# How the Vector engine's separated waits are carried: a scratch column and a small memset in the wait helper

A Trainium2 kernel in raw Bass, reviewed for correctness before it was run.

## The reference

~~~python
import numpy as np
import jax
import jax.numpy as jnp
def _softmax(x, axis=-1):
    return jax.nn.softmax(x, axis=axis)
def _gelu(x):
    return jax.nn.gelu(x, approximate=True)
def _silu(x):
    return jax.nn.silu(x)
def _sigmoid(x):
    return jax.nn.sigmoid(x)
def _layernorm(x, axis=-1, eps=1e-05):
    m = jnp.mean(x, axis=axis, keepdims=True)
    v = jnp.var(x, axis=axis, keepdims=True)
    return (x - m) / jnp.sqrt(v + eps)
def _scatter_add(tgt, idx, src, axis=0):
    return tgt.at[idx].add(src)
def _segment_sum(src, seg, n):
    return jax.ops.segment_sum(src, seg, n)
kernel_name = 'mk_macaron_d1_jaxref_r8_1f5bc4'
def setup_inputs(seed: int=0):
    np.random.seed(seed)
    _w = jnp.asarray
    def _L0_attn_setup():
        import jax, jax.numpy as jnp
        import numpy as np
        FP32_EPS = 1.1920929e-07
        def rms_norm(x):
            return x * jax.lax.rsqrt(jnp.mean(x * x, axis=-1, keepdims=True) + FP32_EPS)
        key = jax.random.key(seed)
        k1, k2, k3, k4 = jax.random.split(key, 4)
        n_embd, n_qkv = (128, 128)
        B, T = (4, 1024)
        def casted_init(k, out_f, in_f):
            s = 3.0 ** 0.5 * in_f ** (-0.5)
            return jax.random.uniform(k, (out_f, in_f), jnp.float32, -s, s)
        return {'x': jax.random.normal(k1, (B, T, n_embd), jnp.float32), 'w_qkv': casted_init(k2, 3 * n_qkv, n_embd), 'w_swiglu': casted_init(k3, 2 * n_embd, n_qkv), 'w_out': casted_init(k4, n_embd, n_embd)}
    _L0_attn_in = _L0_attn_setup()
    def _L0_ffn_setup():
        import jax, jax.numpy as jnp
        import numpy as np
        NUM_KEYS = 128
        TOP_K = 8
        NUM_HEADS = 4
        key = jax.random.key(seed)
        ks = jax.random.split(key, 8)
        b, t, d = (1, 256, 128)
        inter = 256
        E, h, ret = (2048, NUM_HEADS, 64)
        s = 0.02
        return {'hidden_states': jax.random.normal(ks[0], (b, t, d), jnp.float32), 'w_queries': jax.random.normal(ks[1], (h * ret, d), jnp.float32) * s, 'keys': jax.random.normal(ks[2], (h, NUM_KEYS, 2, ret // 2), jnp.float32) * s, 'down_embed': jax.random.normal(ks[3], (E, d), jnp.float32) * s, 'up_embed': jax.random.normal(ks[4], (E, d), jnp.float32) * s, 'w_gate': jax.random.normal(ks[5], (inter, d), jnp.float32) * s, 'w_up': jax.random.normal(ks[6], (inter, d), jnp.float32) * s, 'w_down': jax.random.normal(ks[7], (d, inter), jnp.float32) * s}
    _L0_ffn_in = _L0_ffn_setup()
    _d = {'L0_attn_x': _L0_attn_in['x'], 'L0_attn_w_qkv': _L0_attn_in['w_qkv'], 'L0_attn_w_swiglu': _L0_attn_in['w_swiglu'], 'L0_attn_w_out': _L0_attn_in['w_out'], 'L0_ffn_w_queries': _L0_ffn_in['w_queries'], 'L0_ffn_keys': _L0_ffn_in['keys'], 'L0_ffn_down_embed': _L0_ffn_in['down_embed'], 'L0_ffn_up_embed': _L0_ffn_in['up_embed'], 'L0_ffn_w_gate': _L0_ffn_in['w_gate'], 'L0_ffn_w_up': _L0_ffn_in['w_up'], 'L0_ffn_w_down': _L0_ffn_in['w_down']}
    _x0 = _d['L0_attn_x']
    _d['L0_attn_x'] = jax.random.normal(jax.random.fold_in(jax.random.key(seed), 1), (8, 1024, 128), dtype=_x0.dtype)
    del _x0
    return _d
def reference(L0_attn_x, L0_attn_w_qkv, L0_attn_w_swiglu, L0_attn_w_out, L0_ffn_w_queries, L0_ffn_keys, L0_ffn_down_embed, L0_ffn_up_embed, L0_ffn_w_gate, L0_ffn_w_up, L0_ffn_w_down):
    def _L0_attn_ref(x, w_qkv, w_swiglu, w_out):
        import jax, jax.numpy as jnp
        import numpy as np
        FP32_EPS = 1.1920929e-07
        def rms_norm(x):
            return x * jax.lax.rsqrt(jnp.mean(x * x, axis=-1, keepdims=True) + FP32_EPS)
        qkv = jnp.einsum('btd,ed->bte', rms_norm(x), w_qkv)
        q, k, v = jnp.split(qkv, 3, axis=-1)
        q = rms_norm(q)
        k = rms_norm(k)
        w = jnp.exp(k)
        kv = w * v
        w = jnp.cumsum(w, axis=1)
        kv = jnp.cumsum(kv, axis=1)
        y = kv / (w + 1e-06)
        y = jax.nn.sigmoid(q) * y
        uv = jnp.einsum('bte,fe->btf', y, w_swiglu)
        u, g = jnp.split(uv, 2, axis=-1)
        return x + jnp.einsum('btd,ed->bte', u * jax.nn.silu(g), w_out)
    def _L0_ffn_ref(hidden_states, w_queries, keys, down_embed, up_embed, w_gate, w_up, w_down):
        import jax, jax.numpy as jnp
        import numpy as np
        NUM_KEYS = 128
        TOP_K = 8
        NUM_HEADS = 4
        b, t, d = hidden_states.shape
        h, nk, _, n = keys.shape
        k = TOP_K
        q = (hidden_states @ w_queries.T).reshape(b, t, 2, h, n)
        sim = jnp.einsum('btphn,hkpn->pbthk', q, keys)
        sx, ix = jax.lax.top_k(sim[0], k)
        sy, iy = jax.lax.top_k(sim[1], k)
        all_scores = (sx[..., :, None] + sy[..., None, :]).reshape(b, t, h, k * k)
        all_idx = (ix[..., :, None] * nk + iy[..., None, :]).reshape(b, t, h, k * k)
        scores, pos = jax.lax.top_k(all_scores, k)
        indices = jnp.take_along_axis(all_idx, pos, axis=-1)
        de = down_embed[indices]
        ue = up_embed[indices]
        ew = jnp.einsum('btd,bthkd->bthk', hidden_states, de)
        ew = jax.nn.silu(ew) * jax.nn.softmax(scores, axis=-1)
        experts_states = jnp.einsum('bthk,bthkd->btd', ew, ue)
        mlp = jax.nn.silu(hidden_states @ w_gate.T) * (hidden_states @ w_up.T) @ w_down.T
        return mlp + experts_states
    x = L0_attn_x
    x = x + 0.5 * _L0_ffn_ref(_layernorm(x, axis=-1), L0_ffn_w_queries, L0_ffn_keys, L0_ffn_down_embed, L0_ffn_up_embed, L0_ffn_w_gate, L0_ffn_w_up, L0_ffn_w_down)
    x = x + _L0_attn_ref(_layernorm(x, axis=-1), L0_attn_w_qkv, L0_attn_w_swiglu, L0_attn_w_out)
    x = x + 0.5 * _L0_ffn_ref(_layernorm(x, axis=-1), L0_ffn_w_queries, L0_ffn_keys, L0_ffn_down_embed, L0_ffn_up_embed, L0_ffn_w_gate, L0_ffn_w_up, L0_ffn_w_down)
    return x
_drawn_inputs = setup_inputs
def setup_inputs(seed=0):
    import zlib
    import numpy as np
    out = dict(_drawn_inputs(seed))
    spreads = {}
    factors = {'L0_attn_w_qkv': 5.587,
     'L0_attn_w_swiglu': 3.923,
     'L0_attn_w_out': 3.924,
     'L0_ffn_w_queries': 8.0,
     'L0_ffn_keys': 23.855,
     'L0_ffn_down_embed': 8.0,
     'L0_ffn_up_embed': 8.0,
     'L0_ffn_w_gate': 8.0,
     'L0_ffn_w_up': 8.0,
     'L0_ffn_w_down': 8.0}
    for name, (base, spread) in spreads.items():
        noise = np.random.default_rng([zlib.crc32(name.encode()), seed]).standard_normal(out[name].shape)
        drawn = base * np.exp(spread * noise) if base else spread * noise
        out[name] = jnp.asarray(drawn.astype(out[name].dtype))
    for name, factor in factors.items():
        out[name] = (out[name] * factor).astype(out[name].dtype)
    return out
~~~

## The kernel before

This version passed the check below.

Parts that the change does not touch are left out, as marked.

~~~python
from contextlib import ExitStack
import concourse.bass as bass
from concourse import mybir
F32 = mybir.dt.float32
F16 = mybir.dt.float16
U32 = mybir.dt.uint32
ALU = mybir.AluOpType
ACT = mybir.ActivationFunctionType
AX = mybir.AxisListType
P = 128
TPB = 4
H = 4
K = 8
NK = 128
NA = 16
Q = 4
GR = 32
SL = H * K
LN_EPS = 1e-5
RMS_EPS = 1.1920929e-07
CUM_EPS = 1e-6
def emit(nc, x, w_qkv_t, w_swiglu_t, w_out_t, w_queries, keys_t, down_t, up, w_gu_t, w_down_t, out):
    NT = x.shape[0] // P
    NB = NT // TPB
    x_dram = x.rearrange("(t p) d -> p t d", p=P)
    out_dram = out.rearrange("(t p) d -> p t d", p=P)
    with ExitStack() as ctx:
        def sb(name, shape, dt=F32):
            return ctx.enter_context(nc.sbuf_tensor(name, shape, dt))
        def psum(name, shape):
            return ctx.enter_context(nc.psum_tensor(name, shape, F32))
        def sem(name):
            return ctx.enter_context(nc.semaphore(name))
        x_all = sb("x_all", [P, NT, P])
        keyw = sb("keyw", [P, 2, 2 * H * NK], F16)
        down = sb("down", [P, 2, NA * P], F16)
        upw = sb("upw", [P, NA, P])
        wgu = sb("wgu", [P, 2, 512], F16)
        wdn = sb("wdn", [P, 2, P])
        w_qkv = sb("w_qkv", [P, 3 * P])
        w_sw = sb("w_sw", [P, 2 * P])
        w_o = sb("w_o", [P, P])
        iota_b = sb("iota_b", [P, P, GR], F16)
        iota_a = sb("iota_a", [P, NA, TPB * GR], F16)
        iota_k = sb("iota_k", [P, K])
        ident = sb("ident", [P, P])
        tri = sb("tri", [P, P])
        ones = sb("ones", [P, P])
        mhalf = sb("mhalf", [P, 8])
        xn = sb("xn", [P, TPB, P])
        x_t = sb("x_t", [P, TPB * P])
        xs = sb("xs", [P, 2, 2, TPB * P], F16)
        stats = sb("stats", [P, TPB, 6])
        mv = sb("mv", [P, TPB, 2])
        veps = sb("veps", [P, TPB])
        rstd = sb("rstd", [P, TPB])
        sim = sb("sim", [P, 2, 2 * H * NK])
        top = sb("top", [P, 2, TPB * H, K])
        idx = sb("idx", [P, 2, TPB * H, K], U32)
        idxf = sb("idxf", [P, 2, TPB * H, K])
        pair = sb("pair", [P, TPB * H, K, K])
        score = sb("score", [P, TPB * H, K])
        pos = sb("pos", [P, TPB * H, K], U32)
        rank = sb("rank", [P, 2, TPB * H, K], U32)
        pick = sb("pick", [P, 2, TPB * H, K, K])
        picked = sb("picked", [P, 2, TPB * H, K])
        ab = sb("ab", [P, 2, TPB * SL], F16)
        bclamp = sb("bclamp", [P, TPB * SL])
        wexp = sb("wexp", [P, TPB * H, K])
        wsum = sb("wsum", [P, TPB * H])
        a_t = sb("a_t", [P, TPB * GR], F16)
        b_t = sb("b_t", [P, 2, TPB * GR], F16)
        w_t = sb("w_t", [P, TPB * GR])
        w_hl = sb("w_hl", [P, 2, TPB * GR], F16)
        hot_a = sb("hot_a", [P, NA, TPB * GR], F16)
        vw = sb("vw", [P, 2, NA, TPB * GR], F16)
        vbd = sb("vbd", [P, 2, Q, NA, TPB * GR], F16)
        hot_b = sb("hot_b", [P, 2, P, GR], F16)
        sg = sb("sg", [P, 2, NA, P])
        act_g = sb("act_g", [P, 2, 2, TPB * P])
        act_u = sb("act_u", [P, 2, TPB * P])
        ve2 = sb("ve2", [P, 2, TPB])
        r12 = sb("r12", [P, 2, TPB])
        ssq = sb("ssq", [P, 2 * TPB])
        rqk = sb("rqk", [P, 2 * TPB])
        nrq = sb("nrq", [P, TPB])
        stream = psum("stream", [P, 2, 512])
        turned = psum("turned", [P, TPB * P])
        gate = psum("gate", [P, 2, 2, 512])
        acc = psum("acc", [P, TPB, P])
        w_early = sem("w_early")
        w_late = sem("w_late")
        whi = sem("whi")
        wsplit = sem("wsplit")
        pconst = sem("pconst")
        x_in0 = sem("x_in0")
        x_in1 = sem("x_in1")
        keyw_mm = sem("keyw_mm")
        stat_d = sem("stat_d")
        rstd_d = sem("rstd_d")
        xn_d = sem("xn_d")
        xt_d = sem("xt_d")
        xcp_d = sem("xcp_d")
        xlo_d = sem("xlo_d")
        sim_mm = sem("sim_mm")
        sim_out = sem("sim_out")
        dn_mm = sem("dn_mm")
        dn_out = sem("dn_out")
        mlp_mm = sem("mlp_mm")
        mlp_out = sem("mlp_out")
        mlp_d = sem("mlp_d")
        top_d = sem("top_d")
        tail_d = sem("tail_d")
        exp_d = sem("exp_d")
        pick_d = sem("pick_d")
        v_d = sem("v_d")
        vbd_in = sem("vbd_in")
        hot_d = sem("hot_d")
        g_mm = sem("g_mm")
        sg_d = sem("sg_d")
        up_mm = sem("up_mm")
        res_d = sem("res_d")
        out_d = sem("out_d")
        mstat_d = sem("mstat_d")
        r12_d = sem("r12_d")
        xm_d = sem("xm_d")
        z_d = sem("z_d")
        xs_d = sem("xs_d")
        zt_mm = sem("zt_mm")
        zt_out = sem("zt_out")
        qkv_mm = sem("qkv_mm")
        sq_d = sem("sq_d")
        ss_d = sem("ss_d")
        rqk_d = sem("rqk_d")
        nrq_d = sem("nrq_d")
        ek_d = sem("ek_d")
        eq_d = sem("eq_d")
        kv_d = sem("kv_d")
        prior_d = sem("prior_d")
        sum_mm = sem("sum_mm")
        y_d = sem("y_d")
        yt_mm = sem("yt_mm")
        yt_out = sem("yt_out")
        uv_mm = sem("uv_mm")
        silu_d = sem("silu_d")
        h_d = sem("h_d")
        ht_mm = sem("ht_mm")
        ht_out = sem("ht_out")
        o_mm = sem("o_mm")
        mix_d = sem("mix_d")
        block = ctx.enter_context(nc.Block())
        def wait(eng, s, value):
            if isinstance(value, int) and value <= 0:
                return
            eng.wait_ge(s, value)
        def wait_apart(dve, s, value):
            dve.wait_ge(pconst, N_CONST)
            wait(dve, s, value)
        def schedule(eng, phase, body):
            base = phase * NB
            first = min(2, NB) if NB >= 6 else NB
            for n in range(-2, first):
                body(base, base + n, n >= 0, 0 <= n + 1 < NB, n + 2 < NB, (base + n) % 2)
            if first < NB:
                with eng.Fori(first // 2, NB // 2 - 1) as pair_no:
                    n = eng.snap(pair_no * 2 + base)
                    body(base, n, True, True, True, 0)
                    body(base, n + 1, True, True, True, 1)
                body(base, base + NB - 2, True, True, False, 0)
                body(base, base + NB - 1, True, False, False, 1)
        down_stage = sg[:, 0, :, :].rearrange("p a t -> p (a t)")
        stage = sg[:, 1, :, :].rearrange("p a t -> p (a t)")
        query_stage = stage[:, 0:2 * P].rearrange("p (s d) -> p s d", s=2)
        keys_stage = stage[:, 2 * P:4 * P].rearrange("p (s k) -> p s k", s=2)
        gu_stage = stage[:, 4 * P:8 * P]
        key_ps = [gate[:, :, :, s * NK:(s + 1) * NK].rearrange("p b c k -> p c b k") for s in range(2)]
        N_EARLY = 4
        N_SPLIT = 4
        N_CONST = 8
        STEP_SHIFTED, STEP_PICK, TAIL = 35, 38, 54
        def flat(ap):
            return ap.rearrange("p t d -> p (t d)")
        z_buf = sim[:, 0, 0:512].rearrange("p (t d) -> p t d", t=TPB)
        z_t = sim[:, 0, 512:1024]
        e_q = sim[:, 1, 0:512].rearrange("p (t d) -> p t d", t=TPB)
        y_buf = sim[:, 1, 512:1024].rearrange("p (t d) -> p t d", t=TPB)
        spare = sg[:].rearrange("p b a t -> p (b a t)")
        squares = spare[:, 0:1024]
        wkv = spare[:, 1024:2048].rearrange("p (c t d) -> p c t d", c=2, t=TPB)
        prior = spare[:, 2048:3584].rearrange("p (n c d) -> p n c d", n=6, c=2)
        y_t = spare[:, 3584:4096]
        s_gate = act_g[:, 0, 0, :].rearrange("p (t d) -> p t d", t=TPB)
        h_t = act_g[:, 0, 1, :]
        banks = gate[:].rearrange("p h c f -> p (h c) f")
        qkv = [banks[:, c, :].rearrange("p (t d) -> p t d", t=TPB) for c in range(3)]
        u_ps = banks[:, 3, :].rearrange("p (t d) -> p t d", t=TPB)
        sums = [stream[:, c, :].rearrange("p (t d) -> p t d", t=TPB) for c in range(2)]
        def attention(eng, body):
            def one(i, odd):
                body(i, i + 2 < NB, 0 <= i + 1 < NB, 0 <= i < NB, 0 <= i - 1, odd)
            first = 2 if NB >= 6 else NB + 1
            for i in range(-2, first):
                one(i, i % 2)
            if first == 2:
                with eng.Fori(1, NB // 2 - 1) as row:
                    i = eng.snap(row * 2)
                    body(i, True, True, True, True, 0)
                    body(i + 1, True, True, True, True, 1)
                for i in range(NB - 2, NB + 1):
                    one(i, i % 2)
        def attention_pe(pe):
            pe.wait_ge(res_d, NB)
            def body(i, stat, a, b, c, odd):
                if c:
                    pe.wait_ge(yt_out, i)
                    wait(pe, mix_d, i - 1)
                    for dst, w in ((u_ps, 0), (acc, 1)):
                        for t in range(TPB):
                            mm = pe.matmul(dst[:, t, :], y_t[:, t * P:(t + 1) * P], w_sw[:, w * P:(w + 1) * P],
                                           start=True, stop=True)
                    mm.then_inc(uv_mm, 1)
                if b:
                    pe.wait_ge(kv_d, i + 1)
                    wait(pe, y_d, 3 * i)
                    if odd:
                        pe.wait_ge(prior_d, 3 * i + 3)
                    for t in range(TPB):
                        tile_no = TPB * odd + t
                        if not odd and t >= 2:
                            pe.wait_ge(prior_d, 3 * i + t - 1)
                        for ch in range(2):
                            mm = pe.matmul(sums[ch][:, t, :], tri[:], wkv[:, ch, t, :], start=True, stop=tile_no == 0)
                            if tile_no:
                                before = wkv[:, ch, 0, :] if tile_no == 1 else prior[:, tile_no - 2, ch, :]
                                mm = pe.matmul(sums[ch][:, t, :], ones[:], before, start=False, stop=True)
                    mm.then_inc(sum_mm, 1)
                if a:
                    pe.wait_ge(z_d, i + 2)
                    wait(pe, yt_out, i)
                    for t in range(TPB):
                        mm = pe.transpose(turned[:, t * P:(t + 1) * P], z_buf[:, t, :], ident[:])
                    mm.then_inc(zt_mm, 1)
                    pe.wait_ge(zt_out, i + 2)
                    for ch in range(3):
                        for t in range(TPB):
                            mm = pe.matmul(qkv[ch][:, t, :], z_t[:, t * P:(t + 1) * P],
                                           w_qkv[:, ch * P:(ch + 1) * P], start=True, stop=True)
                    mm.then_inc(qkv_mm, 1)
                if c:
                    pe.wait_ge(h_d, i)
                    for t in range(TPB):
                        mm = pe.transpose(turned[:, t * P:(t + 1) * P], s_gate[:, t, :], ident[:])
                    mm.then_inc(ht_mm, 1)
                    pe.wait_ge(ht_out, i)
                    for t in range(TPB):
                        mm = pe.matmul(acc[:, t, :], h_t[:, t * P:(t + 1) * P], w_o[:], start=True, stop=True)
                    mm.then_inc(o_mm, 1)
                if b:
                    pe.wait_ge(y_d, 3 * i + 3)
                    if a:
                        pe.wait_ge(zt_out, i + 2)
                    for t in range(TPB):
                        mm = pe.transpose(turned[:, t * P:(t + 1) * P], y_buf[:, t, :], ident[:])
                    mm.then_inc(yt_mm, 1)
            attention(pe, body)
        def attention_act(act):
            def body(i, stat, a, b, c, odd):
                if b:
                    act.wait_ge(rqk_d, i + 1)
                    act.wait_ge(nrq_d, i + 1)
                    wait(act, sum_mm, i)
                    wait(act, prior_d, 3 * i)
                    for t in range(TPB):
                        act.activation(wkv[:, 0, t, :], qkv[1][:, t, :], ACT.Exp, scale=rqk[:, TPB + t:TPB + t + 1]).then_inc(ek_d, 1)
                    wait(act, y_d, 3 * i)
                    for t in range(TPB):
                        act.activation(e_q[:, t, :], qkv[0][:, t, :], ACT.Exp, scale=nrq[:, t:t + 1]).then_inc(eq_d, 1)
                    act.wait_ge(eq_d, 5 * i + 4)
                    act.activation(flat(e_q), flat(e_q), ACT.Copy, bias=1.0).then_inc(eq_d, 1)
                if c:
                    act.wait_ge(uv_mm, i)
                    wait(act, ht_mm, i - 1)
                    act.activation(flat(s_gate), flat(acc[:]), ACT.Silu).then_inc(silu_d, 1)
                if a:
                    act.wait_ge(zt_mm, i + 2)
                    act.copy(z_t, turned[:]).then_inc(zt_out, 1)
                    act.wait_ge(qkv_mm, i + 2)
                    wait(act, ss_d, 2 * (i + 1))
                    act.activation(squares, banks[:, 0:2, :].rearrange("p c f -> p (c f)"), ACT.Square).then_inc(sq_d, 1)
                if c:
                    act.wait_ge(ht_mm, i)
                    act.copy(h_t, turned[:]).then_inc(ht_out, 1)
                if b:
                    act.wait_ge(yt_mm, i + 1)
                    act.copy(y_t, turned[:]).then_inc(yt_out, 1)
            act.wait_ge(res_d, NB)
            attention(act, body)
        def attention_pool(pool):
            def body(i, stat, a, b, c, odd):
                if b:
                    pool.wait_ge(kv_d, i + 1)
                    if odd:
                        wait(pool, sum_mm, i - 1)
                        for t in range(3):
                            if t:
                                pool.wait_ge(prior_d, 3 * i + t)
                            else:
                                pool.wait_ge(prior_d, 3 * i)
                            pool.tensor_tensor(prior[:, 3 + t], prior[:, 2 + t], wkv[:, :, t, :], ALU.add).then_inc(prior_d, 1)
                    else:
                        wait(pool, sum_mm, i)
                        for t in range(3):
                            if t:
                                pool.wait_ge(prior_d, 3 * i + t)
                            pool.tensor_tensor(prior[:, t], prior[:, t - 1] if t else wkv[:, :, 0, :],
                                               wkv[:, :, t + 1, :], ALU.add).then_inc(prior_d, 1)
                if a:
                    m = i + 1
                    pool.wait_ge(xm_d, m + 1)
                    wait(pool, zt_mm, m)
                    pool.tensor_tensor(z_buf, xn[:], r12[:, 1, :, None].broadcast_to([P, TPB, P]), ALU.mult).then_inc(z_d, 1)
                    xv = x_all[:, bass.ds(m * TPB, TPB), :]
                    pool.tensor_tensor(xv, xv, xn[:], ALU.add).then_inc(xs_d, 1)
                    pool.wait_ge(ss_d, 2 * m + 2)
                    pool.tensor_tensor(rqk[:], ssq[:], mhalf[:], ALU.pow).then_inc(rqk_d, 1)
                if stat:
                    m = i + 2
                    pool.wait_ge(mstat_d, 12 * m + 12)
                    if a:
                        pool.wait_ge(z_d, i + 2)
                    pool.tensor_tensor(r12[:].rearrange("p c t -> p (c t)"), ve2[:].rearrange("p c t -> p (c t)"), mhalf[:],
                                       ALU.pow).then_inc(r12_d, 1)
            pool.wait_ge(res_d, NB)
            attention(pool, body)
        def attention_dve(dve):
            def body(i, stat, a, b, c, odd):
                if b:
                    dve.wait_ge(ek_d, 4 * i + 4)
                    dve.tensor_tensor(wkv[:, 1], wkv[:, 0], qkv[2], ALU.mult).then_inc(kv_d, 1)
                if a:
                    m = i + 1
                    dve.wait_ge(r12_d, m + 1)
                    wait(dve, xs_d, m)
                    for t in range(TPB):
                        ins = dve.tensor_scalar(xn[:, t, :], x_all[:, m * TPB + t, :], mv[:, t, 0:1],
                                                r12[:, 0, t:t + 1], ALU.subtract, ALU.mult)
                    ins.then_inc(xm_d, 1)
                if b:
                    dve.wait_ge(sum_mm, i + 1)
                    dve.wait_ge(eq_d, 5 * i + 5)
                    wait(dve, yt_mm, i)
                    dve.scalar_tensor_tensor(y_buf, sums[0], CUM_EPS, e_q, ALU.add, ALU.mult).then_inc(y_d, 1)
                    dve.wait_ge(y_d, 3 * i + 1)
                    dve.reciprocal(y_buf, y_buf).then_inc(y_d, 1)
                if c:
                    dve.wait_ge(silu_d, i)
                    dve.tensor_tensor(s_gate, s_gate, u_ps, ALU.mult).then_inc(h_d, 1)
                if b:
                    dve.wait_ge(y_d, 3 * i + 2)
# ... lines 360 to 572 left out
        def _(pool):
            pool.memset(mhalf[:], -0.5).then_inc(pconst, 1)
            pool.memset(ones[:], 1.0).then_inc(pconst, 1)
            pool.iota(iota_k[:], [[1, K]], base=0, channel_multiplier=0,
                      allow_small_or_imprecise_dtypes=True).then_inc(pconst, 1)
            pool.iota(iota_b[:], [[1, P], [0, GR]], base=0, channel_multiplier=0,
                      allow_small_or_imprecise_dtypes=True).then_inc(pconst, 1)
            pool.iota(iota_a[:], [[1, NA], [0, TPB * GR]], base=0, channel_multiplier=0,
                      allow_small_or_imprecise_dtypes=True).then_inc(pconst, 1)
            pool.memset(vbd[:].rearrange("p h q a g -> p (h q a g)").bitcast(U32), 0).then_inc(pconst, 1)
            pool.wait_ge(pconst, 2)
            pool.affine_select(out=tri[:], in_=ones[:], compare_op=ALU.is_ge, fill=0.0, base=0,
                               pattern=[[1, P]], channel_multiplier=-1).then_inc(pconst, 1)
            pool.affine_select(out=ident[:], in_=ones[:], compare_op=ALU.is_equal, fill=0.0, base=0,
                               pattern=[[1, P]], channel_multiplier=-1).then_inc(pconst, 1)
            pool.wait_ge(pconst, N_CONST)
            def body(base, n, cur, nxt, second, odd):
                if second:
# ... lines 591 to 609 left out
        def _(dve):
# ... lines 611 to 744 left out
            for s in range(2):
                v = [keyw[:, i, :].rearrange("p (s h2 h1 k) -> p s h2 h1 k", s=2, h2=2, h1=2)[:, s] for i in range(2)]
                dve.tensor_tensor(v[1], key_ps[s], v[0], ALU.subtract).then_inc(wsplit, 1)
            dve.wait_ge(pconst, N_CONST)
            schedule(dve, 0, body)
            attention_dve(dve)
            schedule(dve, 1, body)
def build_args(nc, arrays):
    names = ["x", "w_qkv_t", "w_swiglu_t", "w_out_t", "w_queries", "keys_t", "down_t", "up", "w_gu_t", "w_down_t"]
    return [nc.dram_tensor(n, arrays[n].shape, mybir.dt.from_np(arrays[n].dtype), kind="ExternalInput").ap() for n in names]
def kernel(L0_attn_x, L0_attn_w_qkv, L0_attn_w_swiglu, L0_attn_w_out, L0_ffn_w_queries, L0_ffn_keys,
# ... lines 756 to 774 left out
    out = nc.dram_tensor("out", arrays["x"].shape, F32, kind="ExternalOutput").ap()
# ... lines 776 to 779 left out
~~~

## The change

The helper `wait_apart` keeps a semaphore wait off the Vector instruction that follows it. It used to do this with an extra wait on `pconst`, which is always satisfied once the constants are built. The new version lets a one-column memset into a scratch tensor, `carrier`, take the wait, so the real instruction is issued behind it on the same in-order queue. No data path reads `carrier`, and no semaphore count changes.

~~~diff
--- before.py
+++ after.py
@@ -83,8 +83,9 @@
         r12 = sb("r12", [P, 2, TPB])
         ssq = sb("ssq", [P, 2 * TPB])
         rqk = sb("rqk", [P, 2 * TPB])
         nrq = sb("nrq", [P, TPB])
+        carrier = sb("carrier", [P, 1])
         stream = psum("stream", [P, 2, 512])
         turned = psum("turned", [P, TPB * P])
         gate = psum("gate", [P, 2, 2, 512])
         acc = psum("acc", [P, TPB, P])
@@ -153,10 +154,10 @@
             if isinstance(value, int) and value <= 0:
                 return
             eng.wait_ge(s, value)
         def wait_apart(dve, s, value):
-            dve.wait_ge(pconst, N_CONST)
             wait(dve, s, value)
+            dve.memset(carrier[:], 0.0)
         def schedule(eng, phase, body):
             base = phase * NB
             first = min(2, NB) if NB >= 6 else NB
             for n in range(-2, first):
~~~

## The check

The check is the build for the chip, then a run in the instruction-level simulator with its race detector on. The run must end, and the outputs must be finite and agree with the reference within bounds. The ways it can end:

A. it passes
B. a data race: two accesses to the same memory (SBUF, PSUM or DRAM) that nothing orders, a PSUM bank conflict among them
C. a semaphore race: a wait that different increments can meet, or an increment or clear that is not ordered with a wait and can change what the wait sees
D. deadlock or hang: instructions wait on each other for ever, whether the build finds the cycle, the simulator stops, or the run times out
E. NaN or inf turns up in an output or on the way
F. wrong values: finite, but they differ from the reference by more than the check allows
G. a read of memory that was never written or still holds another tile's data, or an access out of bounds
H. the build refuses the kernel: no space, an operand or instruction that the hardware rules do not allow, or a check of the builder such as low-precision accumulation
I. the chip stops the program with an error

## The review, before the run

The edit touches one helper and adds one SBUF tensor. The call sites of `wait_apart` lie in the omitted Vector code, so ordering has to be argued from the visible discipline.

**Space.** The listed SBUF tensors come to about 201,900 bytes per partition. `x_all` and `vbd` take 32 KiB each, and `hot_b` and `sg` 16 KiB each. The Trainium skill's SBUF page gives about 208 KiB usable on trn2, so `carrier` at `[P, 1]` fp32 fits. PSUM is untouched.

**Lost `pconst` wait.** `N_CONST = 8` matches the eight Pool increments: `mhalf`, `ones`, three iotas, the `vbd` memset, `tri` and `ident`. The Vector stream still runs `dve.wait_ge(pconst, N_CONST)` before `schedule(dve, 0, body)`. Every later read of a constant is therefore ordered. A helper call before that line would lose the wait, but the visible setup subtraction reads only `key_ps` and `keyw`.

**Semaphore counts and hang.** The memset has no `then_inc`, so `tail_d`, `top_d`, `mstat_d` and the rest keep their totals. The real wait keeps its semaphore and value. No wait is added, so no new cycle or ambiguous increment appears.

**Ordering of the real instruction.** The wait now precedes the memset, and the consumer follows on the same in-order engine. The producer is still ordered before the consumer. When `value <= 0`, `wait` returns early and only the memset is issued, which removes nothing the consumer needed.

**Operands and numerics.** The memset writes fp32 zeros to SBUF from partition 0. It has no inputs, so the quadrant rules are not involved. Nothing reads `carrier`, so outputs, NaN and uninitialised reads are unaffected.

**Writes to `carrier`.** This is the place that deserves the least trust. Every call writes the same 512 bytes, and the memset signals nothing. Two successive memsets are ordered only if the second call's wait covers a Vector instruction issued after the first memset, or if a wait or an explicit drain between the two covers the first.

Program order alone is not treated as enough elsewhere in this kernel. Vector waits on its own `y_d` before the in-place `reciprocal`. Pool waits on its own `z_d` (`if a: pool.wait_ge(z_d, i + 2)`) before overwriting `r12`, which its own earlier instruction read. That second case is a same-engine write after a read. The Trainium skill's VectorE page likewise says the drain between Vector instructions is not a data-visibility fence.

Whether the waits cover the memsets depends on the call pattern:

- **Producer and consumer alternate.** For max 0, call, index 0, max 1, call, index 1, the second wait needs max 1. Max 1 was issued after the first memset, and in-order completion covers it. This is safe.
- **Producers are grouped first.** For max 0 to max 7, then a call waiting for 1, index 0, a call waiting for 2, index 1, the second wait is met by max 1. Max 1 was issued before the first memset, so the two writes to `carrier` are unordered.
- **The value is zero or negative.** The memset has no wait of its own and can follow an earlier one with nothing between.

The constants `STEP_SHIFTED, STEP_PICK, TAIL = 35, 38, 54` suggest long runs of per-group steps, where grouped issue is natural. One uncovered pair is enough for a detector that treats overlapping same-engine writes as unordered. The old helper wrote nothing and could not create such a pair.

The doubt is whether the detector accepts same-engine write after write, and whether every call waits on something recent. No visible line closes either point. A private column per call, or an increment on the memset with a wait before the next one, would close it.

Chances: A 42%, B 49%, C 2%, D 2%, E 0.5%, F 1%, G 0.5%, H 2.5%, I 0.5%.

Forecast: B

## The result

The version failed with a data race.

~~~text
RaceCondition: Single-core race (core 0)
WRITE(carrier) without proper synchronization with prior op WRITE(carrier) which is DVE instruction #28, but this WRITE is only synchronized with DVE instructions through #27.
Prior Instruction I-10370 : DVE Memset wait:S[top_d]>=8 out=[dt.float32@carrier_set:[[1, 128], [1, 1]]] mode=Const constant=0 
Current Instruction I-10380 : DVE Memset wait:S[sim_out]>=4 out=[dt.float32@carrier_set:[[1, 128], [1, 1]]] mode=Const constant=0 
~~~

## The repair

A later version passed the same check. Against the failing version:

~~~diff
--- before.py
+++ after.py
@@ -78,19 +78,19 @@
         hot_b = sb("hot_b", [P, 2, P, GR], F16)
         sg = sb("sg", [P, 2, NA, P])
         act_g = sb("act_g", [P, 2, 2, TPB * P])
         act_u = sb("act_u", [P, 2, TPB * P])
         ve2 = sb("ve2", [P, 2, TPB])
         r12 = sb("r12", [P, 2, TPB])
         ssq = sb("ssq", [P, 2 * TPB])
         rqk = sb("rqk", [P, 2 * TPB])
         nrq = sb("nrq", [P, TPB])
-        carrier = sb("carrier", [P, 1])
+        carrier = sb("carrier", [P, 16])
         stream = psum("stream", [P, 2, 512])
         turned = psum("turned", [P, TPB * P])
         gate = psum("gate", [P, 2, 2, 512])
         acc = psum("acc", [P, TPB, P])
         w_early = sem("w_early")
         w_late = sem("w_late")
         whi = sem("whi")
         wsplit = sem("wsplit")
         pconst = sem("pconst")
@@ -148,21 +148,23 @@
         ht_mm = sem("ht_mm")
         ht_out = sem("ht_out")
         o_mm = sem("o_mm")
         mix_d = sem("mix_d")
         block = ctx.enter_context(nc.Block())
         def wait(eng, s, value):
             if isinstance(value, int) and value <= 0:
                 return
             eng.wait_ge(s, value)
+        carried = [0]
         def wait_apart(dve, s, value):
             wait(dve, s, value)
-            dve.memset(carrier[:], 0.0)
+            carried[0] += 1
+            dve.memset(carrier[:, carried[0] % 16:carried[0] % 16 + 1], 0.0)
         def schedule(eng, phase, body):
             base = phase * NB
             first = min(2, NB) if NB >= 6 else NB
             for n in range(-2, first):
                 body(base, base + n, n >= 0, 0 <= n + 1 < NB, n + 2 < NB, (base + n) % 2)
             if first < NB:
                 with eng.Fori(first // 2, NB // 2 - 1) as pair_no:
                     n = eng.snap(pair_no * 2 + base)
                     body(base, n, True, True, True, 0)
~~~

## Which parts matter

Each of these was run through the same check:

- only the part of the repair at lines 87 to 87 (from `carrier = sb("carrier", [P, 1])`) of the failing version: failed with a data race, as before
- only the part of the repair at lines 157 to 159 (from `def wait_apart(dve, s, value):`) of the failing version: was refused by the build ("IndexError: slice (Some(1), Some(2), None) for dimension 1 is out of range [0, 1] for [128, 1] /   line 166, in schedule: body(base, base + n, n >= 0, 0 <= n + 1 < NB, n + 2 < NB, (base + n) % 2) /   line 728, in body: statistics(n + 2, base)")

## Why

**The fault.** `wait_apart` now ends with `dve.memset(carrier[:], 0.0)`, and `carrier` is one column, `sb("carrier", [P, 1])`. Every call therefore writes the same 128 words. The memset increments no semaphore, so nothing can wait for it directly. It counts as finished only when a later wait is met by an instruction that implies it finished, or behind an explicit drain.

Both instructions in the message are these memsets, each with its caller's wait attached. The earlier one, DVE instruction #28, carries `wait:S[top_d]>=8`. The later one carries `wait:S[sim_out]>=4`. The tool grants the later write only "DVE instructions through #27", one short of the earlier memset.

The arithmetic fits this order of events:

1. Vector work up to #27 completes and is known to have completed.
2. Memset #28 is issued behind the wait on `top_d`. That wait can vouch only for work issued before it, so not for #28 itself.
3. The later memset is issued behind the wait on `sim_out`. Whatever raises `sim_out` to 4 does not imply that #28 has finished.

Both write the same bytes with no semaphore path between them. The detector does not accept the common in-order Vector queue as ordering, so it reports the pair.

The version before had no such write. Its helper issued `dve.wait_ge(pconst, N_CONST)` and the real wait, and touched no memory.

**The repair.** It has two parts, and the run of each alone shows that both are needed.

- **Widening to `[P, 16]` alone** failed with a data race, as before. `carrier[:]` then still names the whole tensor, so every memset overlaps every other.
- **Rotating the column alone** was refused by the build. The first call computes 1 and asks for slice 1 to 2 of a one-column tensor, hence the `IndexError`.

Together they give successive calls different columns, so the reported pair no longer overlaps. No line of the repair is unrelated.

**Cure or silence.** The repair adds no ordering between memsets. It moves writes to the same column apart, far enough that intervening waits cover them in the run that passed. `carried[0]` advances while the program is built, so each memset emitted inside `Fori` keeps one column and rewrites it on every trip. Those rewrites still rely on waits in between.

This is a spacing that passed, not an ordering that holds whatever the call pattern. Sixteen is not shown to be the smallest count that works. An increment on the memset, with a wait before the next one, would order the writes outright (not run).

**Not settled.** Which instruction #27 is, and whether it raised `top_d` to 8, is not printed. Who raises `sim_out`, and where the two calls stand in the Vector code, is not printed.

## On a chip

This overlap would very likely do no harm on a chip: every memset writes the same 0.0 and no visible line reads `carrier`, so either order of landing leaves the same bytes. That rests on the code. The Trainium skill's VectorE page measures stale same-engine reads after writes but reports no measurement of two same-engine writes to the same bytes, so the objection seen here is the checker's.

## The review in hindsight

The review was right. The step that decided it was: "Two successive memsets are ordered only if the second call's wait covers a Vector instruction issued after the first memset", or if a wait or an explicit drain between the two covers the first. That is almost the tool's sentence about #28 and #27. It was supported by visible same-engine waits in the kernel, `y_d` before the in-place `reciprocal` and `z_d` before the rewrite of `r12`, which show that program order was not taken as enough.

One real gap is in the list of call patterns. All three concern a wait on Vector's own producers or a wait that is skipped. The pair that failed waits on two different semaphores, `top_d` and then `sim_out`. The case of a second wait that says nothing about recent Vector work was covered by the general rule but not worked out.

Of the two remedies named, "a private column per call" is close to the repair that passed, which shares sixteen columns among the calls. The other, an increment with a wait, was not run.

## What to carry to other kernels

A memset added only to carry a wait is still a memory write, and the race detector checks it like any other, even when the value never matters. When a helper writes one fixed scratch location on every call, ask what orders one call's write before the next; here the shared in-order queue did not count. Here separate scratch columns needed both a wider tensor and a changing index: widening alone left the race, and rotating alone went out of range. Where columns are reused, the writes still depend on the waits that fall between.
